# A change to a kernel

A Trainium2 kernel in Tile for eight cores. Each change is traced through the code before it is run; then its result is given, and at the end why.

## The inputs

From the reference program:

~~~python
kernel_name = 'mk_sandwich_d1_jaxref_r8_2fe901'
~~~

The reference program's inputs, by name, type and shape, before any split over the cores:

~~~text
L0_attn_x: bfloat16 [1, 2048, 128]
L0_attn_Wq: bfloat16 [128, 128]
L0_attn_Wk: bfloat16 [128, 128]
L0_attn_Wv: bfloat16 [128, 128]
L0_attn_gq: bfloat16 [8]
L0_attn_gk: bfloat16 [8]
L0_attn_Wo: bfloat16 [128, 128]
L0_attn_bo: bfloat16 [128]
L0_attn_ln_w: bfloat16 [128]
L0_attn_ln_b: bfloat16 [128]
L0_ffn_ln_gamma: bfloat16 [128]
L0_ffn_ln_beta: bfloat16 [128]
L0_ffn_router_w: bfloat16 [128, 8]
L0_ffn_gate_up_w: bfloat16 [8, 128, 1024]
L0_ffn_down_w: bfloat16 [8, 512, 128]
L0_ffn_shared_gate_up_w: bfloat16 [128, 256]
L0_ffn_shared_down_w: bfloat16 [128, 128]
~~~

## The kernel

This version passes the check below. Lines that stand in the diff are not repeated here, as marked.

~~~python
import math
import numpy as np
import concourse.bass as bass
import concourse.tile as tile
from concourse import mybir
F32 = mybir.dt.float32
BF16 = mybir.dt.bfloat16
F16 = mybir.dt.float16
ACT = mybir.ActivationFunctionType
ALU = mybir.AluOpType
AX = mybir.AxisListType
NCORES = 8
D = 128
H = 16
HD = 8
TOK = 256
NT = TOK // 128
THRESH = 0.29514
SHARP = 15.0
EPS = 1e-5
E = 8
F = 512
FC = F // 128
SIG10 = 1.0 / (1.0 + math.exp(-10.0))
SIGM10 = 1.0 / (1.0 + math.exp(10.0))
ALL = [list(range(NCORES))]
GROUPS = [(0, 0, 64), (0, 64, 64), (1, 0, 64), (1, 64, 32), (1, 96, 32)]
SLOTS = 4
def input_shard_spec():
    return {"L0_attn_x": (None, ("core_a", "core_b", "hbm"), None)}
def kernel(tc, ins, outs):
    nc = tc.nc
    out = outs[0]
    pid = nc.vector.partition_id()
    NG = len(GROUPS)
    eye = np.eye(128, dtype=np.float16)
    hm = np.zeros((128, H, 32), np.float16)
    for p in range(128):
        hm[p, p // HD, :] = 1.0
    rep = np.zeros((128, 128), np.float16)
    for p in range(128):
        rep[p % HD, p] = 1.0
    iot = np.tile(np.arange(E, dtype=np.float16), (128, 1))
    eye_d = nc.inline_tensor(eye, name="eye_table")
    c16_d = nc.inline_tensor(np.concatenate([rep, hm.reshape(128, -1), iot], axis=1), name="c16_table")
    with (
        tc.sbuf_pool(name="const", bufs=1) as cst,
        tc.sbuf_pool(name="work", bufs=2) as wk,
        tc.sbuf_pool(name="sig", bufs=4) as sgp,
# ... lines 50 to 69 stand in the diff
        g8 = cst.tile([HD, 2], BF16, name="g8")
        nc.gpsimd.dma_start(out=g8[:, 0:1], in_=ins["L0_attn_gq"][:].rearrange("(p o) -> p o", o=1))
        nc.gpsimd.dma_start(out=g8[:, 1:2], in_=ins["L0_attn_gk"][:].rearrange("(p o) -> p o", o=1))
        mhalf = cst.tile([128, 1], F32, name="mhalf")
# ... lines 74 to 79 stand in the diff
        for n in range(NT):
            nc.vector.bn_stats(out=st[:, n, :], in_=x_sb[:, n, :])
        for n in range(NT):
            nc.vector.bn_aggr(out=mv[:, n, :], in_=st[:, n, :])
        for n in range(NT):
            nc.vector.tensor_scalar(out=xch[:, n, :], in0=x_sb[:, n, :], scalar1=mv[:, n, 0:1], scalar2=None, op0=ALU.subtract)
        va = wk.tile([128, 2, NT], F32, name="va")
        nc.vector.tensor_scalar(out=va[:, 1, :], in0=mv[:, :, 1], scalar1=1.0 + EPS, scalar2=EPS * EPS, op0=ALU.mult, op1=ALU.add)
        nc.vector.tensor_scalar(out=va[:, 0, :], in0=mv[:, :, 1], scalar1=EPS, scalar2=None, op0=ALU.add)
        sd = wk.tile([128, 2, NT], F32, name="sd")
        nc.scalar.activation(out=sd[:], in_=va[:], func=ACT.Sqrt)
        xT_ps = ps_s.tile([128, NT, 128], F16, name="xT_ps", tag="s")
        xT = wk.tile([128, NT, 128], F16, name="xT")
# ... lines 93 to 118 stand in the diff
        rn = wk.tile([128, NT, 2 * H], F32, name="rn")
        qkh = wk.tile([128, NT, 2 * H, HD], F16, name="qkh")
        dummy = wk.tile([128, 1], F32, name="dummy")
        qmg = [cst.tile([128, H, m], F16, name=f"qm{g}") for g, (n, p0, m) in enumerate(GROUPS)]
        def make_qm(g, h0, h1):
            n, p0, m = GROUPS[g]
            a = m // 32
            nc.vector.tensor_tensor(
                out=qmg[g][:, h0:h1, :].rearrange("p h (a q) -> p h a q", q=32),
                in0=qT[:, n * 128 + p0 : n * 128 + p0 + m].rearrange("p (o a q) -> p o a q", o=1, q=32).to_broadcast([128, h1 - h0, a, 32]),
# ... lines 129 to 153 stand in the diff
                scalar=lim12[:, n : n + 1],
                in1=qk_ps[:, n, 0 : 2 * D].rearrange("p (h d) -> p h d", d=HD),
# ... lines 156 to 190 stand in the diff
            t = cst.tile(shape, dt, name=name)
            later(nc.sync.dma_start(out=t[:], in_=src))
            return t
        hpms = sorted({128 // m for _, _, m in GROUPS})
        wor = {}
        for hpm in hpms:
            wt = cst.tile([128 // hpm, hpm, D], BF16, name=f"wor{hpm}")
            for i in range(H // hpm):
                later(
                    nc.sync.dma_start(
                        out=wt[i * HD : (i + 1) * HD, :, :],
                        in_=ins["L0_attn_Wo"][i * hpm * HD : (i + 1) * hpm * HD, :].rearrange("(hh d) o -> d hh o", hh=hpm),
                    )
                )
            wor[hpm] = wt
        bob = load([128, D], ins["L0_attn_bo"][:].partition_broadcast(128), "bob")
        gbb = cst.tile([128, 2], BF16, name="gbb")
        later(nc.sync.dma_start(out=gbb[:, 0:1], in_=ins["L0_ffn_ln_gamma"][:].rearrange("(p o) -> p o", o=1)))
        later(nc.sync.dma_start(out=gbb[:, 1:2], in_=ins["L0_ffn_ln_beta"][:].rearrange("(p o) -> p o", o=1)))
        rw = load([128, E], ins["L0_ffn_router_w"][:, :], "rw")
        sgu = load([128, 256], ins["L0_ffn_shared_gate_up_w"][:, :], "sgu")
        sdn = load([128, D], ins["L0_ffn_shared_down_w"][:, :], "sdn")
        guw = cst.tile([128, E, 2 * F], BF16, name="guw")
        dnw = cst.tile([128, E, FC, D], BF16, name="dnw")
# ... lines 215 to 292 stand in the diff
                    out=cg[hh * m : (hh + 1) * m, :].rearrange("p (i d) -> p i d", d=HD),
                    in_=acc[hh * m : (hh + 1) * m, g % SLOTS, :].rearrange("p (i hh d) -> p hh i d", hh=hpm, d=HD)[:, hh],
                )
            if g + SLOTS < NG:
                nc.vector.memset(acc[:, g % SLOTS, :], 0.0)
            yield
            cT_ps = ps_m.tile([128, 128], F16, name="cT_ps", tag="m")
            nc.tensor.transpose(cT_ps[:m, :], cg[:], ident)
            cT = wk.tile([128, hpm, m], F16, name="cT", tag="cT")
            nc.vector.tensor_tensor(out=cT[:m], in0=cT_ps[:m, :].rearrange("p (a b) -> p a b", a=hpm), in1=gTg[g][:], op=ALU.mult)
            yield
# ... lines 304 to 313 stand in the diff
            v1 = wk.tile([128, 1], F32, name="v1", tag="v1")
            nc.gpsimd.tensor_scalar(out=v1[P], in0=s[P, 0:1], scalar1=1.0, scalar2=EPS, op0=ALU.mult, op1=ALU.add)
            r1 = wk.tile([128, 1], F32, name="r1", tag="r1")
            nc.gpsimd.tensor_tensor(out=r1[P], in0=v1[P], in1=mhalf[P], op=ALU.pow)
            yield
            v2 = wk.tile([128, 2], F32, name="v2", tag="v2")
            nc.vector.scalar_tensor_tensor(out=v2[P, 0:1], in0=s[P, 0:1], scalar=r1[P], in1=s[P, 1:2], op0=ALU.mult, op1=ALU.add)
            nc.vector.scalar_tensor_tensor(out=v2[P, 1:2], in0=v2[P, 0:1], scalar=r1[P], in1=mv[P, n, 1:2], op0=ALU.mult, op1=ALU.add)
# ... lines 322 to 328 stand in the diff
            nc.vector.tensor_scalar(out=xb[P], in0=x1c[P], scalar1=r2[P, 1:2], scalar2=None, op0=ALU.mult)
# ... lines 330 to 339 stand in the diff
                    for f in range(nf):
                        lw = guw[:, e, f * 128 : (f + 1) * 128] if e < E else sgu[:, 0:128]
                        o = (k * nf + f) * m
                        nc.tensor.matmul(gu[:, 0, o : o + m], lhsT=lw, rhs=bT[:, :m], start=True, stop=True)
            def up_mm(gu, es):
                nf = FC if es[0] < E else 1
                for k, e in enumerate(es):
                    for f in range(nf):
                        lw = guw[:, e, F + f * 128 : F + (f + 1) * 128] if e < E else sgu[:, 128:256]
                        o = (k * nf + f) * m
                        nc.tensor.matmul(gu[:, 1, o : o + m], lhsT=lw, rhs=combT[:, e, :m] if e < E else bT[:, :m], start=True, stop=True)
            def sig_part(gu, w):
                sgm = wk.tile([128, 512], F16, name="sgm", tag="sgm")
                nc.scalar.activation(out=sgm[:, :w], in_=gu[:, 0, :w], func=ACT.Sigmoid)
                nc.vector.tensor_scalar(out=sgm[:, :w], in0=sgm[:, :w], scalar1=SIGM10, scalar2=None, op0=ALU.max)
                b = wk.tile([128, 512], F16, name="b", tag="b")
# ... lines 356 to 362 stand in the diff
                l_ps = ps_m.tile([128, E], F32, name="l_ps", tag="m")
                nc.tensor.matmul(l_ps[P], lhsT=bT[:, :m], rhs=rw[:], start=True, stop=True)
                mx = wk.tile([128, 8], F32, name="mx", tag="mx")
# ... lines 366 to 376 stand in the diff
                comb = wk.tile([128, E], F16, name="comb", tag="comb")
                nc.vector.tensor_tensor(out=comb[P], in0=cm[P, 0], in1=cm[P, 1], op=ALU.add)
                dg = wk.tile([128, E, 128], F16, name="dg", tag="dg")
                nc.vector.tensor_tensor(
                    out=dg[P, :, :m],
                    in0=comb[P].unsqueeze(2).to_broadcast([m, E, m]),
                    in1=ident[P, p0 : p0 + m].rearrange("p (o q) -> p o q", o=1).to_broadcast([m, E, m]),
                    op=ALU.mult,
                )
                return dg
            def spread(dg):
                cb = ps_m.tile([128, 512], F32, name="cb", tag="m")
                cbv = cb[:, : E * m].rearrange("p (e q) -> p e q", e=E)
                nc.tensor.matmul(cbv, lhsT=ones[P, :], rhs=dg[P, :, :m], start=True, stop=True)
                nc.vector.tensor_tensor(
                    out=combT[:, :, :m],
                    in0=cbv,
                    in1=bT[:, :m].rearrange("p (o q) -> p o q", o=1).to_broadcast([128, E, m]),
                    op=ALU.mult,
                )
            be = 128 // m
            batches = [[E]] + [list(range(i, i + be)) for i in range(0, E, be)]
            ffn = None
            bursts = []
            pend_y = []
            def y_burst():
                nonlocal ffn
                mm = []
                for es, h in pend_y:
                    nf = FC if es[0] < E else 1
                    for k, e in enumerate(es):
                        for f in range(nf):
                            o = (k * nf + f) * m
                            mm.append((h[:, o : o + m], dnw[:, e, f, :] if e < E else sdn[:]))
                pend_y.clear()
# ... lines 412 to 425 stand in the diff
                gate_mm(gu, es)
# ... lines 427 to 441 stand in the diff
            nc.vector.bn_stats(out=st6[P], in_=ffn[P])
            m2 = wk.tile([128, 2], F32, name="m2", tag="m2")
            nc.vector.bn_aggr(out=m2[P], in_=st6[P])
# ... lines 445 to 451 stand in the diff
            nc.vector.tensor_scalar(out=z[P], in0=ffn[P], scalar1=m2[P, 0:1], scalar2=r3[P, 1:2], op0=ALU.subtract, op1=ALU.mult)
            nc.vector.tensor_tensor(out=fin[P, n, :], in0=z[P], in1=xr[P], op=ALU.add)
            yield
            if not tail:
                yield
            ev = evs[g]
# ... lines 458 to 490 stand in the diff
~~~

## The check

Each version is built for the chip and then run in the instruction-level simulator with its race detector on. The run must end, and the outputs must be finite and agree with the reference within bounds. A version can fail by a data race, a semaphore race, a deadlock, NaN or inf, wrong values, a read of memory that it has not written, or a refusal by the build. The simulator fills memory that was never written with NaN and refuses most reads of bytes that still belong to an earlier tile. Tile gives a tile its slot at its first write; tiles of one tag take their slots in the order in which the code first writes them, while other ready work may be reordered; a deadlock over slots is found when the kernel is built.

## Change 1, to the kernel above

~~~diff
--- before.py
+++ after.py
@@ -50,20 +50,21 @@
         tc.psum_pool(name="ps_s", bufs=3) as ps_s,
         tc.psum_pool(name="ps_m", bufs=1) as ps_m,
         tc.sbuf_pool(name="gath", bufs=1) as gp,
+        tc.manual_schedule(engines={mybir.EngineType.PE, mybir.EngineType.Activation, mybir.EngineType.DVE, mybir.EngineType.Pool}),
     ):
         x_sb = cst.tile([128, NT, D], BF16, name="x_sb")
         nc.sync.dma_start(out=x_sb[:], in_=ins["L0_attn_x"][0].rearrange("(n p) d -> p n d", p=128))
         ident = cst.tile([128, 128], F16, name="ident")
         nc.scalar.dma_start(out=ident[:], in_=eye_d[:])
+        wall = cst.tile([128, 3, D], BF16, name="wall")
+        nc.sync.dma_start(out=wall[:, 1, :], in_=ins["L0_attn_Wk"][:, :])
+        nc.scalar.dma_start(out=wall[:, 0, :], in_=ins["L0_attn_Wq"][:, :])
         lnwb = cst.tile([128, 2], BF16, name="lnwb")
         nc.sync.dma_start(out=lnwb[:, 0:1], in_=ins["L0_attn_ln_w"][:].rearrange("(p o) -> p o", o=1))
-        wall = cst.tile([128, 3, D], BF16, name="wall")
-        nc.scalar.dma_start(out=wall[:, 1, :], in_=ins["L0_attn_Wk"][:, :])
         nc.sync.dma_start(out=lnwb[:, 1:2], in_=ins["L0_attn_ln_b"][:].rearrange("(p o) -> p o", o=1))
-        nc.scalar.dma_start(out=wall[:, 0, :], in_=ins["L0_attn_Wq"][:, :])
-        nc.sync.dma_start(out=wall[:, 2, :], in_=ins["L0_attn_Wv"][:, :])
         consts = cst.tile([128, 128 + H * 32 + E], F16, name="consts")
         nc.sync.dma_start(out=consts[:], in_=c16_d[:])
+        nc.sync.dma_start(out=wall[:, 2, :], in_=ins["L0_attn_Wv"][:, :])
         rep_t = consts[0:HD, 0:128]
         hmask = consts[:, 128 : 128 + H * 32].rearrange("p (h q) -> p h q", h=H)
         iota = consts[:, 128 + H * 32 :]
@@ -74,6 +75,14 @@
         nc.gpsimd.memset(mhalf[:], -0.5)
         ones = cst.tile([128, 128], F16, name="ones")
         nc.gpsimd.memset(ones[:], 1.0)
+        mine = gp.tile([128, 2 * TOK], F16, name="mine")
+        every = gp.tile([128, NCORES, 2 * TOK], F16, name="every")
+        fin = gp.tile([128, NT, D], BF16, name="fin")
+        evs = [gp.tile([m, NCORES, D], BF16, name=f"ev{g}") for g, (n, p0, m) in enumerate(GROUPS)]
+        ccm = tc.collective(replica_groups=ALL, shared_outs=[every[:]] + [e[:] for e in evs], sems=1 + NG)
+        cc = ccm.__enter__()
+        warm = wk.tile([128, 1], F32, name="warm")
+        nc.scalar.activation(out=warm[:], in_=ones[:, 0:1], func=ACT.Sqrt)
         st = wk.tile([128, NT, 6], F32, name="st")
         mv = cst.tile([128, NT, 2], F32, name="mv")
         xch = wk.tile([128, NT, D], F16, name="xch")
@@ -93,26 +102,30 @@
         xTs = wk.tile([128, NT, 128], F16, name="xTs")
         for n in range(NT):
             nc.tensor.transpose(xT_ps[:, n, :], xch[:, n, :], ident[:])
+        for n in range(NT):
             nc.vector.tensor_scalar(out=xTs[:, n, :], in0=xT_ps[:, n, :], scalar1=lnwb[:, 0:1], scalar2=None, op0=ALU.mult)
-        sdh = wk.tile([128, NT], F16, name="sdh")
-        nc.vector.tensor_copy(out=sdh[:], in_=sd[:, 1, :])
+            if n == 0:
+                sdh = wk.tile([128, NT], F16, name="sdh")
+                nc.vector.tensor_copy(out=sdh[:], in_=sd[:, 1, :])
         sdT_ps = ps_m.tile([1, NT, 128], F16, name="sdT_ps", tag="m")
         for n in range(NT):
             nc.tensor.transpose(sdT_ps[:, n, :], sdh[:, n : n + 1], ident[:])
         sdT = wk.tile([1, NT, 128], F16, name="sdT")
         nc.vector.tensor_copy(out=sdT[:], in_=sdT_ps[:])
         bq_ps = ps_m.tile([1, 2 * D], F32, name="bq_ps", tag="acc")
+        qk_ps = ps_s.tile([128, NT, 512], F32, name="qk_ps", tag="s")
+        nc.tensor.matmul(qk_ps[:, 0, 0 : 2 * D], lhsT=xTs[:, 0, :], rhs=wall[:, 0:2, :], start=True, stop=False)
         nc.tensor.matmul(bq_ps[:], lhsT=lnwb[:, 1:2], rhs=wall[:, 0:2, :], start=True, stop=True)
+        nc.tensor.matmul(qk_ps[:, 1, 0 : 2 * D], lhsT=xTs[:, 1, :], rhs=wall[:, 0:2, :], start=True, stop=False)
         bq = wk.tile([1, 2 * D], F16, name="bq")
         nc.scalar.copy(out=bq[:], in_=bq_ps[:])
-        nc.scalar.copy(out=xT[:], in_=xT_ps[:])
+        for n in range(NT):
+            nc.tensor.matmul(qk_ps[:, n, 0 : 2 * D], lhsT=sdT[:, n, :], rhs=bq[:], start=False, stop=True)
         rs = cst.tile([128, 2, NT], F32, name="rs")
         nc.vector.reciprocal(out=rs[:], in_=sd[:])
         lim12 = wk.tile([128, NT], F32, name="lim12")
         nc.vector.tensor_scalar(out=lim12[:], in0=rs[:, 1, :], scalar1=1e12, scalar2=None, op0=ALU.mult)
-        mine = gp.tile([128, 2 * TOK], F16, name="mine")
         qT = cst.tile([128, TOK], F16, name="qT")
-        qk_ps = ps_s.tile([128, NT, 512], F32, name="qk_ps", tag="s")
         sq = wk.tile([128, NT, 2 * H, HD], F32, name="sq")
         ss = wk.tile([128, NT, 2 * H], F32, name="ss")
         nrm = wk.tile([128, NT, 2 * H], F32, name="nrm")
@@ -129,25 +142,10 @@
                 in1=hmask[:, h0:h1, :].unsqueeze(2).to_broadcast([128, h1 - h0, a, 32]),
                 op=ALU.mult,
             )
-        gcol_ps = ps_m.tile([128, 2], F32, name="gcol_ps", tag="acc")
-        nc.tensor.matmul(gcol_ps[:], lhsT=rep_t, rhs=g8[:], start=True, stop=True)
-        gcol = cst.tile([128, 2], F32, name="gcol")
-        nc.scalar.copy(out=gcol[:], in_=gcol_ps[:])
-        bd = cst.tile([128, 2, H, HD], F16, name="bd")
-        for t in (1, 0):
-            nc.gpsimd.tensor_scalar(out=bd[:, t], in0=hmask[:, :, 0:HD], scalar1=gcol[:, t : t + 1], scalar2=None, op0=ALU.mult)
-        for n in range(NT):
-            nc.tensor.matmul(qk_ps[:, n, 0 : 2 * D], lhsT=xTs[:, n, :], rhs=wall[:, 0:2, :], start=True, stop=False)
-            nc.tensor.matmul(qk_ps[:, n, 0 : 2 * D], lhsT=sdT[:, n, :], rhs=bq[:], start=False, stop=True)
         gk_ps = ps_s.tile([128, NT, D], F32, name="gk_ps", tag="s")
         v_sb = wk.tile([128, NT, D], F32, name="v_sb")
-        for n in range(NT):
-            nc.scalar.activation(out=sq[:, n].rearrange("p a b -> p (a b)"), in_=qk_ps[:, n, 0 : 2 * D], func=ACT.Square)
-            nc.vector.tensor_reduce(out=ss[:, n, :], in_=sq[:, n], axis=AX.X, op=ALU.add)
-            nc.scalar.activation(out=nrm[:, n, :], in_=ss[:, n, :], func=ACT.Sqrt)
-            if n == NT - 1:
-                nc.scalar.activation(out=dummy[:], in_=nrm[:, n, 0:1], func=ACT.Sigmoid)
-            nc.vector.reciprocal(out=rn[:, n, :], in_=nrm[:, n, :])
+        bd = cst.tile([128, 2, H, HD], F16, name="bd")
+        def l2_scale(n):
             nc.vector.scalar_tensor_tensor(
                 out=qkh[:, n],
                 in0=rn[:, n, :].unsqueeze(2).to_broadcast([128, 2 * H, HD]),
@@ -156,35 +154,105 @@
                 op0=ALU.min,
                 op1=ALU.mult,
             )
+        def l2_transpose(n):
             qkT_ps = ps_m.tile([128, 2, 128], F16, name="qkT_ps", tag="m")
             for t in (0, 1):
                 nc.tensor.transpose(qkT_ps[:, t, :], qkh[:, n, t * H : (t + 1) * H, :].rearrange("p h d -> p (h d)"), ident[:])
+            return qkT_ps
+        def l2_copy(n, qkT_ps):
             nc.vector.tensor_copy(out=qT[:, n * 128 : (n + 1) * 128], in_=qkT_ps[:, 0, :])
             nc.vector.tensor_copy(out=mine[:, n * 128 : (n + 1) * 128], in_=qkT_ps[:, 1, :])
-            if n == 0:
-                make_qm(0, 0, 8)
-                make_qm(0, 8, 16)
+        for n in range(NT):
+            nc.scalar.activation(out=sq[:, n].rearrange("p a b -> p (a b)"), in_=qk_ps[:, n, 0 : 2 * D], func=ACT.Square)
+            nc.vector.tensor_reduce(out=ss[:, n, :], in_=sq[:, n], axis=AX.X, op=ALU.add)
+        for n in range(NT):
+            nc.scalar.activation(out=nrm[:, n, :], in_=ss[:, n, :], func=ACT.Sqrt)
+        nc.scalar.activation(out=dummy[:], in_=nrm[:, NT - 1, 0:1], func=ACT.Sigmoid)
+        nc.scalar.copy(out=xT[:], in_=xT_ps[:])
+        nc.vector.reciprocal(out=rn[:, 0, :], in_=nrm[:, 0, :])
+        l2_scale(0)
+        gcol_ps = ps_m.tile([128, 2], F32, name="gcol_ps", tag="acc")
+        nc.tensor.matmul(gcol_ps[:], lhsT=rep_t, rhs=g8[:], start=True, stop=True)
+        gcol = cst.tile([128, 2], F32, name="gcol")
+        t0_ps = l2_transpose(0)
+        nc.vector.reciprocal(out=rn[:, 1, :], in_=nrm[:, 1, :])
+        l2_copy(0, t0_ps)
+        make_qm(0, 0, 8)
+        make_qm(0, 8, 16)
+        l2_scale(1)
+        nc.vector.tensor_copy(out=gcol[:], in_=gcol_ps[:])
+        for t in (1, 0):
+            nc.vector.tensor_scalar(out=bd[:, t], in0=hmask[:, :, 0:HD], scalar1=gcol[:, t : t + 1], scalar2=None, op0=ALU.mult)
+        flags = {"started": False}
+        accs = {}
+        kv = [mine] + [None] * (NCORES - 1)
+        def unit_list(g, js):
+            m = GROUPS[g][2]
+            kts = [(j, n) for j in js for n in range(NT)]
+            cols = [(j, n, c) for j, n in kts for c in range(0, H * m, 512)]
+            return [(g, cols[i : i + 2]) for i in range(0, len(cols), 2)]
+        def emit_s(u):
+            g, cols = u
+            ps = ps_s.tile([128, 2, 512], F32, name="s_ps", tag="s")
+            q = qmg[g][:].rearrange("p h q -> p (h q)")
+            for k, (j, n, c) in enumerate(cols):
+                nc.tensor.matmul(ps[:, k, :], lhsT=kv[j][:, n * 128 : (n + 1) * 128], rhs=q[:, c : c + 512], start=True, stop=True)
+            sg = sgp.tile([128, 2, 512], F16, name="sg")
+            nc.scalar.activation(out=sg[:], in_=ps[:], func=ACT.Sigmoid, bias=-SHARP * THRESH, scale=SHARP)
+            return sg
+        def emit_av(u, sg):
+            g, cols = u
+            m = GROUPS[g][2]
+            w = HD * (128 // m)
+            acc = accs["acc"]
+            for k, (j, n, c) in enumerate(cols):
+                for b in range(4):
+                    i = c // 128 + b
+                    nc.tensor.matmul(
+                        acc[:, g % SLOTS, i * w : (i + 1) * w],
+                        lhsT=sg[:, k, b * 128 : (b + 1) * 128],
+                        rhs=kv[j][:, TOK + n * 128 + i * w : TOK + n * 128 + (i + 1) * w],
+                        start=not flags["started"],
+                        stop=True,
+                        skip_group_check=True,
+                    )
+                    flags["started"] = True
+        EARLY = 2
+        sched = []
+        for g in range(EARLY):
+            sched += [(u, False) for u in unit_list(g, [0])]
+        NEARLY = len(sched)
+        for g in range(NG):
+            us = unit_list(g, range(0 if g >= EARLY else 1, NCORES))
+            sched += [(u, i == len(us) - 1) for i, u in enumerate(us)]
+        pend = []
+        def push_s(i):
+            u, last = sched[i]
+            pend.append((u, emit_s(u), last))
         for n in range(NT):
             nc.tensor.matmul(qk_ps[:, n, 2 * D : 3 * D], lhsT=xT[:, n, :], rhs=wall[:, 2, :], start=True, stop=True)
+        t1_ps = l2_transpose(1)
+        push_s(0)
+        l2_copy(1, t1_ps)
+        for n in range(NT):
             nc.vector.tensor_scalar(out=v_sb[:, n, :], in0=qk_ps[:, n, 2 * D : 3 * D], scalar1=rs[:, 0, n : n + 1], scalar2=None, op0=ALU.mult)
         for n in range(NT):
             nc.tensor.matmul(gk_ps[:, n, :], lhsT=mine[:, n * 128 : (n + 1) * 128], rhs=bd[:, 1].rearrange("p h d -> p (h d)"), start=True, stop=True)
         nc.vector.tensor_tensor(out=mine[:, TOK:], in0=gk_ps[:].rearrange("p n d -> p (n d)"), in1=v_sb[:].rearrange("p n d -> p (n d)"), op=ALU.mult)
-        every = gp.tile([128, NCORES, 2 * TOK], F16, name="every")
-        fin = gp.tile([128, NT, D], BF16, name="fin")
-        evs = [gp.tile([m, NCORES, D], BF16, name=f"ev{g}") for g, (n, p0, m) in enumerate(GROUPS)]
-        ccm = tc.collective(replica_groups=ALL, shared_outs=[every[:]] + [e[:] for e in evs], sems=1 + NG)
-        cc = ccm.__enter__()
         inc = cc.remote_dma_broadcast_einops(every[:], mine[:], remote_sem=cc.sems[0], repeat="R p f -> S p R f")
         cc.wait_inc(cc.sems[0], inc, acquire=[every[:]])
-        for g in range(1, NG):
-            make_qm(g, 0, H)
-        kv = [mine]
+        accs["acc"] = ps_m.tile([128, SLOTS, D], F32, name="acc", tag="acc")
+        make_qm(1, 0, H)
+        for i in range(1, NEARLY):
+            push_s(i)
+            if len(pend) > 2:
+                pu, psg, pl = pend.pop(0)
+                emit_av(pu, psg)
         last_copy = None
         for j in range(1, NCORES):
             t = cst.tile([128, 2 * TOK], F16, name=f"kv{j}")
             last_copy = nc.vector.tensor_copy(out=t[:], in_=every[:, bass.ds((pid + j) % NCORES, 1), :].rearrange("p o f -> p (o f)"))
-            kv.append(t)
+            kv[j] = t
         def later(d):
             tc.add_manual_dep(d.ins, last_copy.ins.name, mybir.DependencyInfo(mybir.DependencyClass.Sync, mybir.DependencyReason.DATA), reason="after the gather")
         def load(shape, src, name, dt=BF16):
@@ -215,78 +283,53 @@
         for e in range(E):
             later(nc.sync.dma_start(out=guw[:, e, :], in_=ins["L0_ffn_gate_up_w"][e]))
             later(nc.sync.dma_start(out=dnw[:, e, :, :], in_=ins["L0_ffn_down_w"][e].rearrange("(c p) d -> p c d", p=128)))
-        wog = {}
-        for hpm in hpms:
-            p = 128 // hpm
-            wom = wk.tile([128, hpm], F32, name="wom", tag=f"wom{hpm}")
-            nc.vector.tensor_reduce(out=wom[:p], in_=wor[hpm][:], axis=AX.X, op=ALU.add)
-            nc.vector.tensor_scalar(out=wom[:p], in0=wom[:p], scalar1=1.0 / D, scalar2=None, op0=ALU.mult)
-            wt = cst.tile([p, hpm, D], F16, name=f"wog{hpm}")
-            nc.vector.tensor_tensor(out=wt[:], in0=wor[hpm][:], in1=wom[:p].unsqueeze(2).to_broadcast([p, hpm, D]), op=ALU.subtract)
-            wog[hpm] = wt
-        bom = wk.tile([128, 1], F32, name="bom")
-        nc.vector.tensor_reduce(out=bom[:], in_=bob[:], axis=AX.X, op=ALU.add)
-        nc.vector.tensor_scalar(out=bom[:], in0=bom[:], scalar1=1.0 / D, scalar2=None, op0=ALU.mult)
+        wog, bdp, gTg = {}, {}, []
+        xc = cst.tile([128, NT, D], F32, name="xc")
         boc = cst.tile([128, D], F32, name="boc")
-        nc.vector.tensor_scalar(out=boc[:], in0=bob[:], scalar1=bom[:], scalar2=None, op0=ALU.subtract)
-        xc = cst.tile([128, NT, D], F32, name="xc")
-        for n in range(NT):
-            nc.vector.tensor_scalar(out=xc[:, n, :], in0=x_sb[:, n, :], scalar1=mv[:, n, 0:1], scalar2=None, op0=ALU.subtract)
-        bdp = {}
-        for hpm in hpms:
-            bdp[hpm] = cst.tile([128, hpm, H // hpm, HD], F16, name=f"bdp{hpm}")
-            nc.vector.tensor_copy(out=bdp[hpm][:], in_=bd[:, 0].rearrange("p (i hh) d -> p hh i d", hh=hpm))
-        gTg = []
-        for g, (n, p0, m) in enumerate(GROUPS):
-            hpm = 128 // m
-            gt_ps = ps_m.tile([128, 128], F32, name="gt_ps", tag="m")
-            gT = cst.tile([m, hpm, m], F32, name=f"gT{g}")
-            for hh in range(hpm):
-                nc.tensor.matmul(
-                    gt_ps[:m, hh * m : (hh + 1) * m],
-                    lhsT=bdp[hpm][:, hh].rearrange("p i d -> p (i d)"),
-                    rhs=qT[:, n * 128 + p0 : n * 128 + p0 + m],
-                    start=True,
-                    stop=True,
-                )
-            nc.vector.tensor_copy(out=gT[:].rearrange("p a b -> p (a b)"), in_=gt_ps[:m, :])
-            gTg.append(gT)
-        acc = ps_m.tile([128, SLOTS, D], F32, name="acc", tag="acc")
-        flags = {"started": False}
-        def unit_list(g, js):
-            m = GROUPS[g][2]
-            kts = [(j, n) for j in js for n in range(NT)]
-            cols = [(j, n, c) for j, n in kts for c in range(0, H * m, 512)]
-            return [(g, cols[i : i + 2]) for i in range(0, len(cols), 2)]
-        def emit_s(u):
-            g, cols = u
-            ps = ps_s.tile([128, 2, 512], F32, name="s_ps", tag="s")
-            q = qmg[g][:].rearrange("p h q -> p (h q)")
-            for k, (j, n, c) in enumerate(cols):
-                nc.tensor.matmul(ps[:, k, :], lhsT=kv[j][:, n * 128 : (n + 1) * 128], rhs=q[:, c : c + 512], start=True, stop=True)
-            sg = sgp.tile([128, 2, 512], F16, name="sg")
-            nc.scalar.activation(out=sg[:], in_=ps[:], func=ACT.Sigmoid, bias=-SHARP * THRESH, scale=SHARP)
-            return sg
-        def emit_av(u, sg):
-            g, cols = u
-            m = GROUPS[g][2]
-            w = HD * (128 // m)
-            for k, (j, n, c) in enumerate(cols):
-                for b in range(4):
-                    i = c // 128 + b
+        def setup():
+            yield
+            for n in range(NT):
+                nc.vector.tensor_scalar(out=xc[:, n, :], in0=x_sb[:, n, :], scalar1=mv[:, n, 0:1], scalar2=None, op0=ALU.subtract)
+            for hpm in hpms:
+                bdp[hpm] = cst.tile([128, hpm, H // hpm, HD], F16, name=f"bdp{hpm}")
+                nc.vector.tensor_copy(out=bdp[hpm][:], in_=bd[:, 0].rearrange("p (i hh) d -> p hh i d", hh=hpm))
+            yield
+            for g, (n, p0, m) in enumerate(GROUPS):
+                yield
+                hpm = 128 // m
+                if g >= EARLY:
+                    make_qm(g, 0, H)
+                gt_ps = ps_m.tile([128, 128], F32, name="gt_ps", tag="m")
+                gT = cst.tile([m, hpm, m], F32, name=f"gT{g}")
+                for hh in range(hpm):
                     nc.tensor.matmul(
-                        acc[:, g % SLOTS, i * w : (i + 1) * w],
-                        lhsT=sg[:, k, b * 128 : (b + 1) * 128],
-                        rhs=kv[j][:, TOK + n * 128 + i * w : TOK + n * 128 + (i + 1) * w],
-                        start=not flags["started"],
+                        gt_ps[:m, hh * m : (hh + 1) * m],
+                        lhsT=bdp[hpm][:, hh].rearrange("p i d -> p (i d)"),
+                        rhs=qT[:, n * 128 + p0 : n * 128 + p0 + m],
+                        start=True,
                         stop=True,
-                        skip_group_check=True,
                     )
-                    flags["started"] = True
+                nc.vector.tensor_copy(out=gT[:].rearrange("p a b -> p (a b)"), in_=gt_ps[:m, :])
+                gTg.append(gT)
+            for _ in range(4):
+                yield
+            for hpm in hpms:
+                p = 128 // hpm
+                wom = wk.tile([128, hpm], F32, name="wom", tag=f"wom{hpm}")
+                nc.vector.tensor_reduce(out=wom[:p], in_=wor[hpm][:], axis=AX.X, op=ALU.add)
+                nc.vector.tensor_scalar(out=wom[:p], in0=wom[:p], scalar1=1.0 / D, scalar2=None, op0=ALU.mult)
+                wt = cst.tile([p, hpm, D], F16, name=f"wog{hpm}")
+                nc.vector.tensor_tensor(out=wt[:], in0=wor[hpm][:], in1=wom[:p].unsqueeze(2).to_broadcast([p, hpm, D]), op=ALU.subtract)
+                wog[hpm] = wt
+            bom = wk.tile([128, 1], F32, name="bom")
+            nc.vector.tensor_reduce(out=bom[:], in_=bob[:], axis=AX.X, op=ALU.add)
+            nc.vector.tensor_scalar(out=bom[:], in0=bom[:], scalar1=1.0 / D, scalar2=None, op0=ALU.mult)
+            nc.vector.tensor_scalar(out=boc[:], in0=bob[:], scalar1=bom[:], scalar2=None, op0=ALU.subtract)
         def rest(g, tail):
             n, p0, m = GROUPS[g]
             hpm = 128 // m
             P = slice(p0, p0 + m)
+            acc = accs["acc"]
             cg = wk.tile([128, m], F16, name="cg", tag="cg")
             for hh in range(hpm):
                 nc.vector.tensor_copy(
@@ -304,10 +347,10 @@
             a_ps = ps_m.tile([128, D], F32, name="a_ps", tag="m")
             for hh in range(hpm):
                 nc.tensor.matmul(a_ps[P, :], lhsT=cT[:m, hh, :], rhs=wog[hpm][:, hh, :], start=hh == 0, stop=hh == hpm - 1)
-            a = wk.tile([128, D], F32, name="a", tag="a")
+            a = wk.tile([128, D], F32, name="a", tag=f"a{g}", bufs=1)
             nc.vector.tensor_tensor(out=a[P], in0=a_ps[P, :], in1=boc[P], op=ALU.add)
             yield
-            s = wk.tile([128, 2], F32, name="s12", tag="s12")
+            s = wk.tile([128, 2], F32, name="s12", tag=f"s12{g}", bufs=1)
             junk = wk.tile([128, 2, D], F32, name="junk", tag="junk")
             nc.vector.scalar_tensor_tensor(out=junk[P, 0], in0=a[P], scalar=1.0 / D, in1=a[P], op0=ALU.mult, op1=ALU.mult, accum_out=s[P, 0:1])
             nc.vector.scalar_tensor_tensor(out=junk[P, 1], in0=a[P], scalar=2.0 / D, in1=xc[P, n, :], op0=ALU.mult, op1=ALU.mult, accum_out=s[P, 1:2])
@@ -322,7 +365,7 @@
             r2 = wk.tile([128, 2], F32, name="r2", tag="r2")
             nc.gpsimd.tensor_scalar(out=r2[P, 0:1], in0=v2[P, 1:2], scalar1=1.0 + EPS, scalar2=EPS * EPS, op0=ALU.mult, op1=ALU.add)
             nc.gpsimd.tensor_tensor(out=r2[P, 1:2], in0=r2[P, 0:1], in1=mhalf[P], op=ALU.pow)
-            x1c = wk.tile([128, D], F32, name="x1c", tag="x1c")
+            x1c = wk.tile([128, D], F32, name="x1c", tag=f"x1c{g}", bufs=1)
             nc.vector.scalar_tensor_tensor(out=x1c[P], in0=a[P], scalar=r1[P], in1=xc[P, n, :], op0=ALU.mult, op1=ALU.add)
             yield
             xb = wk.tile([128, D], F16, name="xb", tag="xb")
@@ -330,10 +373,10 @@
             yield
             bT_ps = ps_m.tile([128, 128], F16, name="bT_ps", tag="m")
             nc.tensor.transpose(bT_ps[:, :m], xb[P], ident[P, p0 : p0 + m])
-            bT = wk.tile([128, 128], F16, name="bT", tag="bT")
+            bT = wk.tile([128, 128], F16, name="bT", tag=f"bT{g}", bufs=1)
             nc.vector.tensor_scalar(out=bT[:, :m], in0=bT_ps[:, :m], scalar1=gbb[:, 0:1], scalar2=gbb[:, 1:2], op0=ALU.mult, op1=ALU.add)
             yield
-            combT = wk.tile([128, E, 128], F16, name="bTc", tag="bTc")
+            combT = wk.tile([128, E, 128], F16, name="bTc", tag=f"bTc{g}", bufs=1)
             def gate_mm(gu, es):
                 nf = FC if es[0] < E else 1
                 for k, e in enumerate(es):
@@ -356,7 +399,7 @@
                 nc.vector.scalar_tensor_tensor(out=b[:, :w], in0=gu[:, 0, :w], scalar=-10.0, in1=sgm[:, :w], op0=ALU.max, op1=ALU.mult)
                 return b
             def h_part(gu, b, w):
-                h = wk.tile([128, 512], BF16, name="h", tag="h", bufs=4)
+                h = wk.tile([128, 512], BF16, name="h", tag=f"h{g}", bufs=3)
                 nc.vector.scalar_tensor_tensor(out=h[:, :w], in0=b[:, :w], scalar=10.0 * SIG10, in1=gu[:, 1, :w], op0=ALU.min, op1=ALU.mult)
                 return h
             def router():
@@ -366,11 +409,13 @@
                 nc.vector.max(out=mx[P], in_=l_ps[P])
                 ix = wk.tile([128, 8], mybir.dt.uint32, name="ix", tag="ix")
                 nc.vector.max_index(out=ix[P], in_max=mx[P], in_values=l_ps[P])
+                ixf = wk.tile([128, 2], F32, name="ixf", tag="ixf")
+                nc.vector.tensor_copy(out=ixf[P], in_=ix[P, 0:2])
+                return mx, ixf
+            def router_weights(mx, ixf):
                 w2 = wk.tile([128, 2], F32, name="w2", tag="w2")
                 nc.scalar.activation(out=w2[P, 0:1], in_=mx[P, 1:2], func=ACT.Sigmoid, bias=mx[P, 0:1], scale=-1.0)
                 nc.scalar.activation(out=w2[P, 1:2], in_=mx[P, 0:1], func=ACT.Sigmoid, bias=mx[P, 1:2], scale=-1.0)
-                ixf = wk.tile([128, 2], F32, name="ixf", tag="ixf")
-                nc.vector.tensor_copy(out=ixf[P], in_=ix[P, 0:2])
                 cm = wk.tile([128, 2, E], F32, name="cm", tag="cm")
                 for i in range(2):
                     nc.vector.tensor_scalar(out=cm[P, i], in0=iota[P], scalar1=ixf[P, i : i + 1], scalar2=w2[P, i : i + 1], op0=ALU.is_equal, op1=ALU.mult)
@@ -412,14 +457,18 @@
                 y = ps_m.tile([128, D], F32, name="y_ps", tag="m")
                 for i, (l, r) in enumerate(mm):
                     nc.tensor.matmul(y[P, :], lhsT=l, rhs=r, start=i == 0, stop=i == len(mm) - 1)
-                new = wk.tile([128, D], F32, name="ffn", tag="ffn", bufs=3)
+                new = wk.tile([128, D], F32, name="ffn", tag=f"ffn{g}", bufs=2)
                 if ffn is None:
                     nc.vector.tensor_copy(out=new[P], in_=y[P, :])
                 else:
                     nc.vector.tensor_tensor(out=new[P], in0=y[P, :], in1=ffn[P], op=ALU.add)
                 ffn = new
             nmm = 0
-            dg = router()
+            rt = router()
+            yield
+            dg = router_weights(*rt)
+            yield
+            ready = []
             for i, es in enumerate(batches):
                 w = len(es) * (FC if es[0] < E else 1) * m
                 gu = ps_s.tile([128, 2, 512], F32, name="gu_ps", tag="s")
@@ -427,15 +476,14 @@
                 if i == 1:
                     spread(dg)
                 up_mm(gu, es)
-                b = sig_part(gu, w)
-                yield
-                h = h_part(gu, b, w)
-                yield
                 if nmm >= 16:
                     y_burst()
                     nmm = 0
-                pend_y.append((es, h))
+                b = sig_part(gu, w)
+                pend_y.append((es, h_part(gu, b, w)))
                 nmm += w // m
+                yield
+                yield
             y_burst()
             yield
             st6 = wk.tile([128, 6], F32, name="st6", tag="st6")
@@ -445,7 +493,7 @@
             r3 = wk.tile([128, 2], F32, name="r3", tag="r3")
             nc.gpsimd.tensor_scalar(out=r3[P, 0:1], in0=m2[P, 1:2], scalar1=1.0, scalar2=EPS, op0=ALU.mult, op1=ALU.add)
             nc.gpsimd.tensor_tensor(out=r3[P, 1:2], in0=r3[P, 0:1], in1=mhalf[P], op=ALU.pow)
-            xr = wk.tile([128, D], F32, name="xr", tag="xr")
+            xr = wk.tile([128, D], F32, name="xr", tag=f"xr{g}", bufs=1)
             nc.vector.tensor_scalar(out=xr[P], in0=x1c[P], scalar1=mv[P, n, 0:1], scalar2=None, op0=ALU.add)
             yield
             z = wk.tile([128, D], F32, name="z", tag="z")
@@ -458,33 +506,23 @@
             k = cc.remote_dma_broadcast_einops(ev[:], fin[P, n, :], remote_sem=cc.sems[1 + g], repeat="R p f -> S p R f")
             cc.wait_inc(cc.sems[1 + g], k, acquire=[ev[:]])
             nc.sync.dma_start(out=out[0].rearrange("(r t) d -> t r d", r=NCORES)[n * 128 + p0 : n * 128 + p0 + m], in_=ev[:])
-        sched = []
-        EARLY = 2
-        for g in range(EARLY):
-            sched += [(u, False) for u in unit_list(g, [0])]
-        for g in range(NG):
-            us = unit_list(g, range(0 if g >= EARLY else 1, NCORES))
-            sched += [(u, i == len(us) - 1) for i, u in enumerate(us)]
-        running = []
+        running = [setup()]
         def step():
             for r in list(running):
                 if next(r, "end") == "end":
                     running.remove(r)
-        pend = []
-        for ui, (u, last) in enumerate(sched):
-            pend.append((u, emit_s(u), last))
-            if len(pend) > 2:
-                pu, psg, pl = pend.pop(0)
-                emit_av(pu, psg)
-                if pl:
-                    running.append(rest(pu[0], pu[0] == NG - 1))
-            step()
-            if u[0] >= NG - 1:
-                step()
-        for pu, psg, pl in pend:
+        def pop_av():
+            pu, psg, pl = pend.pop(0)
             emit_av(pu, psg)
             if pl:
                 running.append(rest(pu[0], pu[0] == NG - 1))
+        for i in range(NEARLY, len(sched)):
+            push_s(i)
+            if len(pend) > 2:
+                pop_av()
+            step()
+        while pend:
+            pop_av()
         while running:
             step()
         ccm.__exit__(None, None, None)
~~~

### Trace

1. Hunks in order.
 - Header: adds `tc.manual_schedule(engines={PE, Activation, DVE, Pool})`; reorders the loads of `wall`, `lnwb`, `consts`.
 - Preamble: moves `mine`, `every`, `fin`, `evs` and `ccm.__enter__()` up; adds `warm`, a Sqrt on ACT.
 - Norm: both `xT_ps` transposes precede the scalings; `sdh` is copied after n = 0; the `qk_ps` matmuls move up, the groups of n = 0 and 1 interleaved.
 - Q/K: `l2_scale`, `l2_transpose`, `l2_copy` are split out; `gcol` and `bd` move to DVE; `xT` is copied later.
 - Attention: `unit_list`, `emit_s`, `emit_av`, `sched` move up; the first NEARLY units run before the kv copies; `accs["acc"]`, tag "acc".
 - Setup becomes a generator, `running = [setup()]`.
 - `rest`: tags per group (`a`, `s12`, `x1c`, `bT`, `bTc`, `h`, `ffn`, `xr`); the router is split; the batch body becomes one segment.
 - Main loop: starts at NEARLY, one `step()` per unit.

2. PSUM space. Tag "s" peaks at [128,2,512] F32 = 4 KiB, two banks, three slots: 6 banks. `ps_m` has "m" and "acc", one bank each. `acc` is 4×128×4 = 2048 bytes. The sum is 8 banks, which fits.

3. With four engines held to written order, does a "s" slot wait on something written later? First writes run `xT_ps`, `qk_ps`, `s_ps` of `push_s(0)`, `gk_ps`, `s_ps` of `push_s(1)`. The first three fill three slots. `gk_ps` needs `xT_ps` released: its last reader is `nc.scalar.copy(out=xT[:], in_=xT_ps[:])`, written before `push_s(0)`. `push_s(1)` needs `qk_ps` or the first `s_ps`; the last `qk_ps` readers are the `v_sb` scalings, and the first `s_ps` is read by its own sigmoid. Both stand earlier, so every wait points backwards.

4. Tag "m", one slot. `sdT_ps` is read by `sdT` before `t0_ps = l2_transpose(0)`. `l2_copy(0, t0_ps)` is written before `t1_ps = l2_transpose(1)`, and `push_s(0)` between the latter and its copy takes only "s". Tag "acc": `bq_ps` is read by the `bq` copy, then `gcol_ps` by `gcol`, then `acc` is first written in `emit_av`. No cycle.

5. Can interleaved groups clear each other's bits in `qk_ps`? Index n strides 512 fp32, so n = 0 and n = 1 lie in different banks; `bq_ps` is in a third. The Trainium skill's PSUM page says that `first_mm` clears one bank by the quadrants written. The two `start=False` matmuls thus find set bits and add. The V matmul later opens cols 256:384 with `start=True` in the same bank: bits are cleared, data stays, and the Q/K groups have ended. Its write is ordered after the Square and `l2_scale` reads, as Tile tracks whole banks.

6. New reads in `push_s(0)`. `unit_list(0, [0])`: m = 64, H*m = 1024, cols (0,0,0),(0,0,512),(0,1,0),(0,1,512); two units. Unit 0 needs `mine[:, 0:128]` and `qmg[0]`, written by `l2_copy(0, ...)` and the two `make_qm(0, ...)` calls. Unit 1 needs `mine[:, 128:256]`, from `l2_copy(1, t1_ps)`, before `push_s(1)`. Units 2 and 3 use `qmg[1]`; `make_qm(1, 0, H)` reads `qT[:, 64:128]` and precedes the loop. All are written first.

7. Early AV. NEARLY = 4. `pend` is 1 after unit 0, 2 after unit 1, 3 after unit 2 (pop unit 0), 3 after unit 3 (pop unit 1), leaving 2. V is read at `kv[0][:, TOK+...]`, written by the product into `mine[:, TOK:]`. At most three `sg` live at once against bufs=4. Only the first matmul has start=True; later columns find cleared bits and overwrite, then add. Slot 0 for g = 4 gets zeros from `rest(0)`, whose data add onto set bits.

8. Broadcast. `mine` is complete when `remote_dma_broadcast_einops` is written, and no later line writes it. Copies into `kv[j]` follow `wait_inc(..., acquire=[every[:]])`. `kv` was built with eight entries, so `kv[j] = t` is in range. Entering the collective early moves its opening further ahead of the first use; `every` and `evs` sit in `gp` with bufs=1, and no line ahead of the opening writes them. All cores run the same order, so waits for peers meet broadcasts already written before them.

9. Does `setup` finish before `rest(0)` uses its names? Step 1 yields; step 2 writes `xc`, `bdp`; step 3 yields; steps 4 to 8 do g = 0..4; step 12 writes `wog` and `boc`. Group 0 holds indices 4..17; unit 17 is popped at i = 19, step 16. So `gTg[0]`, `wog`, `boc`, `xc` exist. `make_qm(2)` comes in step 6, while group 2's first unit is index 32. `make_qm(3)` and `make_qm(4)` come in steps 7 and 8, before indices 48 and 56. The order holds with room.

10. `h{g}` with bufs=3. For m = 64 the batches are [E] and four of two experts. `nmm` runs 1, 9, 17, with three `h` pending; at i = 3 the burst is written before `h_part`, freeing three. Then 8, 16, two pending, last burst. Live peak 3. For m = 32: 1, 17, burst, one more; peak 2. `ffn{g}`: two bursts, the second reading the first; two slots suffice.

11. Shared two-slot tags with overlapping `rest`s. Starts fall at step 16 (g0), 30 (g1), 46 (g2), 54 (g3), 61 (g4); lags of 7 or more. The longest shared life is `dg`, from `router_weights` in segment 10 to the `spread` in the i = 1 batch, about three segments. `mx`, `ixf`, `r1`, `xb`, `m2`, `r3` live about one. So no third claimant meets two live tiles. Tiles that live longer (among them `x1c`, `bT`, `bTc`) have their own tag. Each "m" and "s" tile inside `rest` is written and last read within one segment: `l_ps` ends with `max_index`, and `gu` now ends with `h_part` before the yields.

12. `combT`: `spread(dg)` at i = 1 precedes the `up_mm` that reads it; batch 0 reads only `bT`. `up_mm` and `gate_mm` write separate banks of `gu`.

13. New operands. `gcol` by `nc.vector.tensor_copy` takes one PSUM input; the DVE `bd` product has an F32 [128,1] scalar and SBUF tensors. `warm` reads `ones`, memset by Pool earlier. All legal. The SBUF growth is roughly 11 KiB for `h`, 6 for `bTc`, 3.5 for `ffn`, several of 0.5 to 1.5; the large tensors (`guw` 16 KiB, `dnw` 8, `every` 8, `evs` 10, kv 7, `qmg` 8) stay far below 208 KiB.

14. `later` loads wait for `last_copy`, written before them; `wog` on DVE reads `wor` after its DMA, which depends only on DVE work already earlier in the queue. No loop between SP and DVE.

15. Weighing: no place yields a fault. The leftover doubt is how the builder pairs manual order with the collective's own instructions, which the printed lines do not show. The riskiest new access is `push_s(0)` reading half-written `mine` and `qmg[0]`; `l2_copy(0, t0_ps)` and `make_qm(0, 8, 16)` close it. The forecast is a pass.

Verdict before the run: it passes the check (chance of passing: 80 in 100).

### Result

The version passed the check.

## Why change 1 passed

A near version deadlocked:

~~~text
concourse.bass_interp.DeadlockException: Deadlock detected!
Tile x1c_1963 (needed by I-1964, InstTensorScalarPtr from kernel.py::369) is waiting for a slot of tag 'x1c' (without tag= or offset=, a tile's tag is its name) of pool 'work' (bufs=2); all of that tag's slots are held by x1c_1496, x1c_1700.
If the tiles on a line above must be live at the same time, raise bufs= for their tag or give some of them another tag.
Core 0, ins I-1966, InstBNStats from kernel.py::490 deadlocked waiting for instruction I-1964, InstTensorScalarPtr from kernel.py::369 to start in instruction I-1966
[cut]
~~~

From that version to this one (the hunks that bear on the fault; 5 others are left out):

~~~diff
--- before.py
+++ after.py
@@ -366,5 +366,5 @@
             nc.gpsimd.tensor_scalar(out=r2[P, 0:1], in0=v2[P, 1:2], scalar1=1.0 + EPS, scalar2=EPS * EPS, op0=ALU.mult, op1=ALU.add)
             nc.gpsimd.tensor_tensor(out=r2[P, 1:2], in0=r2[P, 0:1], in1=mhalf[P], op=ALU.pow)
-            x1c = wk.tile([128, D], F32, name="x1c", tag="x1c")
+            x1c = wk.tile([128, D], F32, name="x1c", tag=f"x1c{g}", bufs=1)
             nc.vector.scalar_tensor_tensor(out=x1c[P], in0=a[P], scalar=r1[P], in1=xc[P, n, :], op0=ALU.mult, op1=ALU.add)
             yield
~~~

The change could most easily have broken at the lifetime of `x1c`. The tile is written in the fifth segment of `rest` and last read by `nc.vector.tensor_scalar(out=xr[P], in0=x1c[P], ...)`, in segment 21 for m = 64 and 17 for m = 32. Groups 2, 3 and 4 start at steps 46, 54 and 61. Their tiles are therefore live over steps 50–66, 58–70 and 65–77, and three are live at step 65.

With one tag and bufs=2, group 4's write at step 65 needs a slot that group 2's `xr` is the first to free, at step 66. `tc.manual_schedule` lists DVE, so `xr` cannot move ahead of the waiting write.

The near version's message shows this: `x1c_1963` waits while `x1c_1496` and `x1c_1700` hold both slots, likely groups 4, 2 and 3. The `InstBNStats` behind I-1964 is likely group 2's, written just before its `xr`. `tag=f"x1c{g}", bufs=1` gives each group its own slot, so no such wait arises.

The rule comes from the message (a tag has bufs slots) and from the written DVE order in the code. The earlier kernel also had the shared tag, but no manual schedule. Its written order also never had three of these tiles live: it called `step()` twice for each unit of the last group and had two fewer segments before `xr`, so groups 2, 3 and 4 held them over its steps 54–68, 63–73 and 77–87. The deadlock gives no program, so no chip is reached.

The trace in hindsight. Step 11 decided it: starts at 16, 30, 46, 54 and 61 recount correctly, and it names `x1c` among the tiles that "have their own tag". It did not count that life, which is 17 segments for m = 64.

Step 11 is false in "segment 10": `router_weights` runs in segment 9 and `spread` in segment 12, still three apart.

Step 15 weighs only an access, `push_s(0)`, as the riskiest; the near run broke instead at the slots of `x1c`.

The doubt in step 15 about manual order beside the collective's instructions rested on unseen behaviour; the result settles it for this version in the simulator.

To carry over. When a change fixes an engine's order as written and interleaves generators, count for each shared tag the steps from a tile's first write to its last read. Compare the largest number live at once with bufs, the last groups included, where starts lie closer together.
